# A change to a kernel

A Trainium2 kernel in raw Bass for eight cores. Each change is traced through the code before it is run; then its result is given, and at the end why.

## The inputs

From the reference program:

~~~python
kernel_name = 'mk_seq_postln_d1_jaxref_1024_fc5a3f'
def setup_inputs(seed: int = 0):
    np.random.seed(seed)
    _w = jnp.asarray
    def _L0_attn_setup():
        import jax, jax.numpy as jnp
        import numpy as np
        NUM_HEADS = 16
        key = jax.random.key(seed)
        ks = jax.random.split(key, 9)
        B, L, D = (8, 1024, 1024)
        H, dk, dv = (NUM_HEADS, 64, 64)
        s = 0.02
        return {'x': jax.random.normal(ks[0], (B, L, D), dtype=jnp.float32), 'Wq': jax.random.normal(ks[1], (D, H * dk), dtype=jnp.float32) * s, 'bq': jax.random.normal(ks[2], (H * dk,), dtype=jnp.float32) * s, 'Wk': jax.random.normal(ks[3], (D, H * dk), dtype=jnp.float32) * s, 'bk': jax.random.normal(ks[4], (H * dk,), dtype=jnp.float32) * s, 'Wv': jax.random.normal(ks[5], (D, H * dv), dtype=jnp.float32) * s, 'bv': jax.random.normal(ks[6], (H * dv,), dtype=jnp.float32) * s, 'Wo': jax.random.normal(ks[7], (H * dv, D), dtype=jnp.float32) * s, 'bo': jax.random.normal(ks[8], (D,), dtype=jnp.float32) * s}
    _L0_attn_in = _L0_attn_setup()
    def _L0_ffn_setup():
        import jax, jax.numpy as jnp
        import numpy as np
        EPS = 1e-05
        def _quantize(W):
            gamma = jnp.mean(jnp.abs(W))
            return jnp.clip(jnp.round(W / (gamma + EPS)), -1.0, 1.0)
        key = jax.random.key(seed)
        k_x, k_w1, k_b1, k_w2, k_b2 = jax.random.split(key, 5)
        n_embd = 1024
        d_ff = 4 * n_embd
        B, S = (4, 4096)
        bound1 = 1.0 / np.sqrt(n_embd)
        bound2 = 1.0 / np.sqrt(d_ff)
        x = jax.random.normal(k_x, (B, S, n_embd), dtype=jnp.float32)
        W1 = jax.random.uniform(k_w1, (d_ff, n_embd), jnp.float32, -bound1, bound1)
        b1 = jax.random.uniform(k_b1, (d_ff,), jnp.float32, -bound1, bound1)
        W2 = jax.random.uniform(k_w2, (n_embd, d_ff), jnp.float32, -bound2, bound2)
        b2 = jax.random.uniform(k_b2, (n_embd,), jnp.float32, -bound2, bound2)
        return {'x': x, 'W1': W1, 'b1': b1, 'W2': W2, 'b2': b2}
    _L0_ffn_in = _L0_ffn_setup()
    _d = {
        "L0_attn_x": _L0_attn_in["x"],
        "L0_attn_Wq": _L0_attn_in["Wq"],
        "L0_attn_bq": _L0_attn_in["bq"],
        "L0_attn_Wk": _L0_attn_in["Wk"],
        "L0_attn_bk": _L0_attn_in["bk"],
        "L0_attn_Wv": _L0_attn_in["Wv"],
        "L0_attn_bv": _L0_attn_in["bv"],
        "L0_attn_Wo": _L0_attn_in["Wo"],
        "L0_attn_bo": _L0_attn_in["bo"],
        "L0_ffn_W1": _L0_ffn_in["W1"],
        "L0_ffn_b1": _L0_ffn_in["b1"],
        "L0_ffn_W2": _L0_ffn_in["W2"],
        "L0_ffn_b2": _L0_ffn_in["b2"],
    }
    _x0 = _d["L0_attn_x"]
    _d["L0_attn_x"] = jax.random.normal(jax.random.fold_in(jax.random.key(seed), 1), (2, 8192, 1024), dtype=_x0.dtype)
    del _x0
    return _d
~~~

## The kernel

This version passes the check below. Parts that the changes do not touch are left out, as marked.

~~~python
import numpy as np
import concourse.bass as bass
import concourse.mybir as mybir
from concourse.bass_utils import run_bass_kernel_spmd
from contextlib import ExitStack
F32 = mybir.dt.float32
BF16 = mybir.dt.bfloat16
AF = mybir.ActivationFunctionType
ALU = mybir.AluOpType
AX = mybir.AxisListType
AP = bass.AP
NB = 4
NP = 16
STEPS = 32
QSTEPS = 64
PIECES = 2
BATCH = 4
HSTEPS = NP * STEPS
TOTAL = NB * HSTEPS
DRAIN = 3
PTR = 8
QR = 3
WR = 6
CR = 3
O_AT = 25
SOFT_SCALE = float(2.0 ** -10)
LN_EPS = 1e-5
QN = 4096 * 1024
RECS = 2
NORMS = RECS + 3
NORM_LAG = 3
LN_GAP = 13
def slots_of(group):
    return 64 if group[0] == "f2" else 16
def ffn_groups(h):
    return ([("o", h, t) for t in range(4)] + [("f1", h, i) for i in range(16)]
            + [("f2", h, i) for i in range(4)])
PRO = ([("k", 0, m) for m in range(4)] + [("q", 0, 0)] + [("v", 0, f) for f in range(4)])
HEADS = [[("q", 0, m) for m in range(1, 4)] + [("k", h, m) for h in range(1, 4) for m in range(4)]
         + [("v", h, f) for h in range(1, 4) for f in range(4)]
         + [("q", h, m) for h in range(1, 4) for m in range(4)]] + [ffn_groups(h) for h in range(3)]
ATT = [g for head in HEADS for g in head]
TAIL = ffn_groups(3)
GROUPS = PRO + ATT + TAIL
GIDX = {g: i for i, g in enumerate(GROUPS)}
NPRO, NATT = len(PRO), len(PRO) + len(ATT)
def value_step(p, g):
    if g < 6:
        r = (4, 4, 6, 6, 7, 7)[g]
    elif g == STEPS - 1:
        r = g + 2
    else:
        r = g + 3 if (g + 2) % BATCH == 1 else g + 2
    return STEPS * p + r
def sum_step(p, b):
    return STEPS * p + BATCH * b + BATCH + 1
assert all(value_step(0, g) < g + PTR for g in range(STEPS))
assert all(sum_step(0, g // BATCH) < g + PTR for g in range(STEPS))
VALUES = {}
for unit in range(NB * NP * STEPS):
    VALUES.setdefault(value_step(unit // STEPS, unit % STEPS), []).append((unit // STEPS, unit % STEPS))
SUMS = {sum_step(p, b): (p, b) for p in range(NB * NP) for b in range(STEPS // BATCH)}
def value_count(p, g):
    return STEPS * p + g + 1
def is_switch(group, k):
    return k % 8 == 4 if group[0] == "f2" else k == 8
def plan():
    at = {}
# ... lines 69 to 96 left out
FILL_AT = plan()
FILL = [0] * (TOTAL + DRAIN)
# ... lines 99 to 101 left out
ENDS = {FILL_AT[G][-1]: G for G in range(NPRO, NATT)}
def bank(G):
    if G < NPRO:
        return G % 3, G - 3
    if G < NATT:
        return 0, (G - 1 if G > NPRO else 6)
    i = G - NATT
    return i % 3, (G - 3 if i >= 3 else G - 1 if i == 0 else -1)
def side_plan():
    ends = set(ENDS)
    norm, prep = {}, {}
    def is_free(s, long):
        return not (s in norm or s in ends or s - 1 in ends or s + 1 in ends
                    or s % STEPS in (1, 2) or long and s % STEPS == 0)
    for p in range(NB * NP - 1):
        s = STEPS * (p + 1) + 4
        for k in range(NORMS):
            while not is_free(s, False):
                s += 1
            norm[s] = (p, k)
            s += 1
    s = 6
    for i in range(128):
        if i in (32, 64):
            s += 14
        while not is_free(s, i >= 64) or i >= 64 and s + 1 in norm:
            s += 1
        prep[s] = i
        s += 4 if i < 64 else 3
    return norm, prep
NORM, PREP = side_plan()
NORMED = {p: s for s, (p, k) in NORM.items() if k == NORMS - 1}
assert all(NORMED[NP * h - 1] < HSTEPS * h + O_AT for h in range(1, NB))
THR_AT = {s: i // 32 for s, i in PREP.items() if i in (31, 63)}
PREP_AT = {i: s for s, i in PREP.items()}
def chunk_group(c):
    h, i = c // 48, c % 48
    if i < 16:
        return GIDX["f1", h, i], True
    return GIDX["f2", h, (i - 16) // 8], (i - 16) % 8 == 7
def chunk_inc(c):
    return sum(1 for k in range(c + 1) if not chunk_group(k)[1])
CHUNK_INC = [chunk_inc(c) for c in range(48 * NB)]
STAGED = [g for g in PRO + ATT if g[0] == "q" or (g[0] in "kv" and g[1] >= 1)]
SIDX = {g: i for i, g in enumerate(STAGED)}
def staged_count(n, ring):
    return sum(32 if STAGED[k][0] == "q" else 16 for k in range(n + 1) if k % ring == n % ring)
SR = 3
KV_AT = 11
def build_nc():
    nc = bass.Bass("TRN2", target_bir_lowering=False)
    def dram(name, shape, dtype=F32, kind="ExternalInput"):
        return nc.dram_tensor(name, shape, dtype, kind=kind)
    xh = dram("x", [2048, 1024])
    xth = dram("xT", [NB, 128, 4096])
    wh = {k: dram(n, [128, 8192]) for k, n in (("q", "Wq"), ("k", "Wk"), ("v", "Wv"), ("o", "Wo"))}
# ... lines 158 to 160 left out
    yh = dram("y", [2048, 1024], kind="ExternalOutput")
    wq1h = dram("wq1", [16, 128, 2048], BF16, "Internal")
    wq2h = dram("wq2", [16, 128, 2048], BF16, "Internal")
    qsh = dram("qs", [NB, 64, 8192], BF16, "Internal")
    ksh = dram("ks", [NB, 128, 4096], BF16, "Internal")
    vsh = dram("vs", [NB, 128, 4096], BF16, "Internal")
    gscrh = dram("gscr", [256], F32, "Internal")
    off = [16512]
    def alloc(name, shape, dtype):
        at = off[0]
        nbytes = shape[-1] * (2 if dtype == BF16 else 4)
        off[0] = at + ((nbytes + 31) // 32) * 32
        assert off[0] <= 229344, f"sbuf overflow at {name}: {off[0]}"
        return nc.alloc_sbuf_tensor_at(name, shape, dtype, offset=at)
    K = alloc("K", [128, 4096], BF16)
    V = alloc("V", [128, 4096], BF16)
    ones = alloc("ones", [128, 32], BF16)
    Q = alloc("Q", [128, QR * 1024], BF16)
    PT = alloc("PT", [128, PTR * 1024], BF16)
# ... lines 180 to 184 left out
    x1 = alloc("x1", [128, 4096], F32)
    bo_bc = alloc("bo_bc", [128, 1024], F32)
    b2_bc = alloc("b2_bc", [128, 1024], F32)
    stg = alloc("stg", [128, SR * 1024], BF16)
    Wch = alloc("Wch", [128, CR * 1024], F32)
    tq = alloc("tq", [128, 1024], BF16)
    qout = alloc("qout", [128, 2048], BF16)
    b1c = alloc("b1c", [128, 32], F32)
    bvc = alloc("bvc", [128, 8], F32)
    gcol = alloc("gcol", [128, 64], F32)
    gacc = alloc("gacc", [128, 2], F32)
    grow = alloc("grow", [128, 128], F32)
    gsum = alloc("gsum", [128, 2], F32)
    thr = alloc("thr", [128, 4], F32)
    stats = alloc("stats", [128, 12], F32)
    mv = alloc("mv", [128, 8], F32)
    rstd = alloc("rstd", [128, 4], F32)
    vareps = alloc("vareps", [128, 1], F32)
    mhalf = alloc("mhalf", [128, 1], F32)
    warm = alloc("warm", [1, 16], F32)
    A0 = off[0]
    W = {"k": alloc("Wk_sb", [128, 8192], BF16), "v": alloc("Wv_sb", [128, 8192], BF16)}
    C0 = off[0]
    W["q"] = alloc("Wq_sb", [128, 8192], BF16)
    xT = [alloc(f"xT{i}", [128, 4096], BF16) for i in range(3)]
# ... lines 210 to 212 left out
    Wo = alloc("Wo_sb", [128, 8192], BF16)
# ... lines 214 to 219 left out
    with ExitStack() as es:
        E = es.enter_context
        psS = E(nc.psum_tensor("psS", [128, 2048], F32))
        psO = E(nc.psum_tensor("psO", [128, 1024], F32))
        psF = E(nc.psum_tensor("psF", [128, 1024], F32))
        def sem(name):
            return E(nc.semaphore(name))
        sW = {k: sem(f"sW{k}") for k in "kqvo"}
        sXT = [sem(f"sXT{i}") for i in range(3)]
        sBias, sBias2 = sem("sBias"), sem("sBias2")
        sStg = [sem(f"sStg{i}") for i in range(SR)]
        sQ = [sem(f"sQ{i}") for i in range(QR)]
        sK = [sem(f"sK{i}") for i in range(4)]
        sV = [sem(f"sV{i}") for i in range(4)]
        sRing = [sem(f"sRing{i}") for i in range(WR)]
        sWch = [sem(f"sWch{i}") for i in range(CR)]
        sQw = [sem(f"sQw{i}") for i in range(2)]
        sGs, sGr = sem("sGs"), sem("sGr")
        sX1 = [sem(f"sX1{i}") for i in range(4)]
        sY = [sem(f"sY{i}") for i in range(4)]
        sX1T = [sem(f"sX1T{i}") for i in range(2)]
        pS, pV, pF, pW, pX = sem("pS"), sem("pV"), sem("pF"), sem("pW"), sem("pX")
        pU = sem("pU")
        aExp = sem("aExp")
        vInit, vEv, vO, vRec, vMul = sem("vInit"), sem("vEv"), sem("vO"), sem("vRec"), sem("vMul")
        vHalf, vSwap, vSum = sem("vHalf"), sem("vSwap"), sem("vSum")
        vPrep, vGacc, vX1bf, vLn1, vY = sem("vPrep"), sem("vGacc"), sem("vX1bf"), sem("vLn1"), sem("vY")
# ... lines 247 to 249 left out
        def out_banks(G):
            i = bank(G)[0]
            if i == 0:
                return psF[:, 0:512], psF[:, 512:1024]
            at = (i - 1) * 1024
            return psS[:, at:at + 512], psS[:, at + 512:at + 1024]
        @blk.gpsimd
        def _(e):
            def load_xt(h):
                e.dma_start(xT[h % 3][:, :], AP(xth, h * 524288, [[4096, 128], [1, 4096]])
                            ).then_inc(sXT[h % 3], 16)
            def load_w(k):
                e.dma_start(W[k][:, :], wh[k].ap()[:, :]).then_inc(sW[k], 16)
            e.memset(mhalf[:, :], -0.5).then_inc(gInit, 1)
            load_xt(0)
# ... lines 265 to 269 left out
            def load_x1(h, t):
                if h > 0:
                    e.wait_ge(sY[t], 16 * h)
                e.dma_start(x1[:, t * 1024:t * 1024 + 1024],
                            AP(xh, (h * 512 + t * 128) * 1024, [[1024, 128], [1, 1024]])).then_inc(sX1[t], 16)
            def add_bo(h, t):
                e.wait_ge(sX1[t], 16 * (h + 1))
                e.tensor_tensor(x1[:, t * 1024:t * 1024 + 1024], x1[:, t * 1024:t * 1024 + 1024],
                                bo_bc[:, :], ALU.add).then_inc(gBo, 1)
            def add_b2(h, t):
                e.wait_ge(vLn1, 4 * h + t + 1)
                e.tensor_tensor(x1[:, t * 1024:t * 1024 + 1024], x1[:, t * 1024:t * 1024 + 1024],
                                b2_bc[:, :], ALU.add).then_inc(gB2, 1)
            def inverse_std(t):
                inverse[0] += 1
                e.wait_ge(vMv, inverse[0])
                if inverse[0] > 1:
                    e.wait_ge(gRstd, inverse[0] - 1)
                e.tensor_scalar(vareps[:, :], mv[:, 2 * t + 1:2 * t + 2], LN_EPS, None, ALU.add).then_inc(gVar, 1)
                e.wait_ge(gVar, inverse[0])
                e.tensor_tensor(rstd[:, t:t + 1], vareps[:, :], mhalf[:, :], ALU.pow).then_inc(gRstd, 1)
# ... lines 291 to 293 left out
            for s in range(TOTAL):
# ... lines 295 to 297 left out
                    inverse_std(GROUPS[ENDS[s]][2] - 1)
                    inverse_std(GROUPS[ENDS[s]][2])
                if s in ENDS:
                    kind, h, i = GROUPS[ENDS[s]]
                    if (kind, h, i) == ("q", 0, 3):
                        e.wait_ge(pF, ENDS[s] + 1)
                        load_xt(3)
                    if (kind, h, i) == ("k", 3, 3):
                        e.wait_ge(pF, ENDS[s] + 1)
                        e.dma_start(Wo[:, :], wh["o"].ap()[:, :]).then_inc(sW["o"], 16)
                        for t in range(4):
                            load_x1(0, t)
                        for t in range(4):
                            add_bo(0, t)
                    if kind == "o":
                        add_b2(h, i)
# ... lines 314 to 324 left out
        def _(e):
            e.dma_start(bk_bc[:, :], AP(bkh, 0, [[0, 128], [1, 1024]])).then_inc(sBias, 16)
            e.dma_start(bq_bc[:, :], AP(bqh, 0, [[0, 128], [1, 1024]])).then_inc(sBias, 16)
            e.dma_start(bvc[:, :], bvh.ap()[:, :]).then_inc(sBias, 16)
            e.dma_start(b1c[:, :], b1h.ap()[:, :]).then_inc(sBias, 16)
            def store_stage(G):
                kind, h, m = GROUPS[G]
                e.wait_ge(vEv, 2 * G + 2)
                n = SIDX[kind, h, m]
                at = (n % SR) * 1024
# ... lines 335 to 345 left out
            def load_q(p):
                h, j = p // 8, p % 8
                n = SIDX["q", h, j // 2]
                e.wait_ge(sStg[n % SR], staged_count(n, SR))
                if p >= QR:
                    e.wait_ge(pS, QSTEPS * (p - QR + 1))
                for par in range(2):
                    e.dma_start(Q[64 * par:64 * par + 64, (p % QR) * 1024:(p % QR) * 1024 + 1024],
                                AP(qsh, h * 524288 + j * 1024, [[8192, 64], [1, 1024]])).then_inc(sQ[p % QR], 16)
            def load_kv(h, m):
                p = NP * h - 1
# ... lines 357 to 362 left out
                e.dma_start(K[:, m * 1024:m * 1024 + 1024],
                            AP(ksh, h * 524288 + m * 1024, [[4096, 128], [1, 1024]])).then_inc(sK[m], 16)
                e.wait_ge(pV, value_count(p, 8 * m + 7))
                e.dma_start(AP(V, m * 128, [[4096, 128], [512, 8], [1, 128]]),
                            AP(vsh, h * 524288 + m * 128, [[4096, 128], [512, 8], [1, 128]])).then_inc(sV[m], 16)
            def load_chunk(c):
                if c >= WR:
                    G, ends = chunk_group(c - WR)
                    if ends:
                        e.wait_ge(pF, G + 1)
                    else:
                        e.wait_ge(pW, CHUNK_INC[c - WR])
                else:
                    e.wait_ge(pF, GIDX["q", 3, 3] + 1)
                i = c % 48
                if i < 16:
                    e.dma_start(ring[c % WR][:, :], AP(wq1h, i * 262144, [[2048, 128], [1, 2048]])
                                ).then_inc(sRing[c % WR], 16)
                else:
                    e.dma_start(ring[c % WR][:, :], AP(wq2h, (i % 16) * 262144, [[2048, 128], [1, 2048]])
                                ).then_inc(sRing[c % WR], 16)
            def prep_load(i):
                if i >= CR:
                    e.wait_ge(vPrep, i - CR + 1)
                src = w1h if i % 64 < 32 else w2h
                e.dma_start(Wch[:, (i % CR) * 1024:(i % CR) * 1024 + 1024],
                            AP(src, (i % 32 // 2) * 262144 + (i % 2) * 1024, [[2048, 128], [1, 1024]])
                            ).then_inc(sWch[i % CR], 16)
            def prep_store(i):
                e.wait_ge(vPrep, i + 1)
                dst = wq1h if i % 64 < 32 else wq2h
                e.dma_start(AP(dst, (i % 32 // 2) * 262144 + (i % 2) * 1024, [[2048, 128], [1, 1024]]),
                            qout[:, (i % 2) * 1024:(i % 2) * 1024 + 1024]).then_inc(sQw[i % 2], 16)
            def threshold(w):
                e.wait_ge(vGacc, w + 1)
                e.dma_start(AP(gscrh, 128 * w, [[1, 128], [1, 1]]), gacc[:, w:w + 1]).then_inc(sGs, 16)
                e.wait_ge(sGs, 16 * (w + 1))
                e.dma_start(grow[:, :], AP(gscrh, 128 * w, [[0, 128], [1, 128]])).then_inc(sGr, 16)
            def transpose_x1(h, t):
                e.wait_ge(vX1bf, 4 * h + t + 1)
                e.dma_start_transpose(AP(x1T, t * 128, [[4096, 128], [512, 8], [1, 128]]),
                                      x1bf[t % 2][:, :]).then_inc(sX1T[t % 2], 16)
            def store_y(h, t):
                e.wait_ge(vY, 4 * h + t + 1)
                e.dma_start(AP(yh, (h * 512 + t * 128) * 1024, [[1024, 128], [1, 1024]]),
                            x1[:, t * 1024:t * 1024 + 1024]).then_inc(sY[t], 16)
# ... lines 409 to 411 left out
            e.wait_ge(pS, 1)
            e.dma_start(bo_bc[:, :], AP(boh, 0, [[0, 128], [1, 1024]])).then_inc(sBias2, 16)
            e.dma_start(b2_bc[:, :], AP(b2h, 0, [[0, 128], [1, 1024]])).then_inc(sBias2, 16)
            for i in range(CR):
                prep_load(i)
            chunk = 0
            for s in range(TOTAL):
                if s in ENDS:
                    G = ENDS[s]
# ... lines 421 to 428 left out
                if s in PREP:
                    i = PREP[s]
                    if i + CR < 128:
                        prep_load(i + CR)
                    if i >= 64:
                        prep_store(i)
                if s in THR_AT:
                    threshold(THR_AT[s])
                if s % QSTEPS == 20 and 2 <= s // QSTEPS + 1 < NB * 8:
                    load_q(s // QSTEPS + 1)
                if (s - KV_AT) % 8 == 0 and KV_AT <= (s + STEPS) % HSTEPS < KV_AT + STEPS:
                    h = (s + STEPS) // HSTEPS
                    if 1 <= h < NB:
                        load_kv(h, ((s + STEPS) % HSTEPS - KV_AT) // 8)
                while chunk < 48 * NB:
# ... lines 444 to 448 left out
                        last = FILL_AT[G][15 if i < 16 else (i - 16) % 8 * 8 + 7]
                    else:
                        last = ENDS_OF["q", 3, 3]
                    if max(last, PREP_AT[65 + 2 * min(chunk, 31)]) > s:
                        break
                    if chunk < 48:
                        e.wait_ge(sQw[0], 16 * min(chunk + 1, 32))
                        e.wait_ge(sQw[1], 16 * min(chunk + 1, 32))
                    load_chunk(chunk)
                    chunk += 1
            for t in range(4):
                transpose_x1(NB - 1, t)
            while chunk < 48 * NB:
                load_chunk(chunk)
# ... lines 463 to 468 left out
        def _(e):
            def group_wait(G, second):
                prev = bank(G)[1]
                if prev >= 0:
                    e.wait_ge(vEv, 2 * prev + 1 + second)
            def proj_operands(G, tile, kc, lo, hi):
                kind, h, i = GROUPS[G]
                w, x = W[kind], xT[h % 3]
                if kind == "v":
                    at = kc * 1024 + (2 * i + tile) * 128
                    return w[lo:hi, at:at + 128], x[lo:hi, kc * 512:kc * 512 + 512]
                at = kc * 1024 + tile * 512
                return x[lo:hi, kc * 512 + i * 128:kc * 512 + i * 128 + 128], w[lo:hi, at:at + 512]
            def out_operands(G, tile, m, lo, hi):
                t, at = GROUPS[G][2], m * 1024 + tile * 512
                return A2[lo:hi, m * 512 + t * 128:m * 512 + t * 128 + 128], Wo[lo:hi, at:at + 512]
            def ffn1_operands(G, tile, kc, lo, hi):
                _, h, i = GROUPS[G]
                at = tile * 1024 + kc * 128
                return ring[(48 * h + i) % WR][lo:hi, at:at + 128], x1T[lo:hi, kc * 512:kc * 512 + 512]
            def ffn2_operands(G, tile, oc, lo, hi):
                _, h, i = GROUPS[G]
                c = 48 * h + 16 + 8 * i + oc // 4
                at = oc * 512 + (i // 2 * 2 + tile) * 128
                return hT[lo:hi, at:at + 128], ring[c % WR][lo:hi, (oc % 4) * 512:(oc % 4) * 512 + 512]
            OPERANDS = {"k": proj_operands, "q": proj_operands, "v": proj_operands, "o": out_operands,
                        "f1": ffn1_operands, "f2": ffn2_operands}
            def group_inputs(G):
                kind, h, i = GROUPS[G]
                if kind in "kqv" and (i == 0 or G == NPRO):
                    e.wait_ge(sXT[h % 3], 16 * (h // 3 + 1))
                    e.wait_ge(sW[kind], 16)
                if kind == "o":
                    if i == 0:
                        e.wait_ge(sW["o"], 16)
                    e.wait_ge(vMul, NP * h + 4 * i + 4)
                if kind == "f1":
                    if i == 0:
                        e.wait_ge(sX1T[0], 32 * (h + 1))
                        e.wait_ge(sX1T[1], 32 * (h + 1))
                    c = 48 * h + i
                    e.wait_ge(sRing[c % WR], 16 * (c // WR + 1))
                if kind == "f2" and i == 0:
                    e.wait_ge(vEv, 2 * G)
            def chunk_input(G, oc):
                _, h, i = GROUPS[G]
                c = 48 * h + 16 + 8 * i + oc // 4
                e.wait_ge(sRing[c % WR], 16 * (c // WR + 1))
            switches = [0]
            def filler_slots(G):
                kind = GROUPS[G][0]
                n = slots_of(GROUPS[G])
                X, Y = out_banks(G)
                def pair(kc, outs):
                    w = 128 // PIECES
                    for c in range(PIECES):
                        for upper in range(2):
                            tile, out = outs[upper]
                            lo = 64 * upper
                            st, mv_ = OPERANDS[kind](G, tile, kc, lo, lo + 64)
                            last = e.matmul(out[w * c:w * c + w, :], st[:, w * c:w * c + w], mv_,
                                            start=(k == 0), stop=(k == n - 1), tile_position=(lo, w * c))
                    return last
                group_inputs(G)
                for k in range(n):
                    if kind == "f2":
                        c, u = k // 8, k % 8
                        kc, side = 4 * c + u % 4, (u // 4 + c) % 2
                        if u == 0:
                            chunk_input(G, kc)
                    else:
                        kc, side = k % 8, k // 8
                    if is_switch(GROUPS[G], k):
                        e.wait_ge(pX, switches[0])
                    if k == 0:
                        group_wait(G, 1)
                    last = pair(kc, ((0, X), (1, Y)) if side == 0 else ((1, Y), (0, X)))
                    if k == n - 1:
                        last.then_inc(pF, 1)
                    elif is_switch(GROUPS[G], k + 1):
                        switches[0] += 1
                        last.then_inc(pX, 1)
                    elif kind == "f2" and k % 8 == 7:
                        last.then_inc(pW, 1)
                    yield
            def whole_group(G):
                kind = GROUPS[G][0]
                n = slots_of(GROUPS[G]) // 2
                X, Y = out_banks(G)
                group_inputs(G)
                for kc in range(n):
                    if kind == "f2" and kc % 4 == 0:
                        chunk_input(G, kc)
                    for tile, out in enumerate((X, Y)):
                        if kc == 0:
                            group_wait(G, tile)
                        st, mv_ = OPERANDS[kind](G, tile, kc, 0, 128)
                        mm = e.matmul(out, st, mv_, start=(kc == 0), stop=(kc == n - 1))
                    if kc == n - 1:
                        mm.then_inc(pF, 1)
                    elif kind == "f2" and kc % 4 == 3:
                        mm.then_inc(pW, 1)
            def filler():
                for G in range(NPRO, NATT):
                    yield from filler_slots(G)
            def scores(s):
                p, g = s // STEPS, s % STEPS
                h, pq = p // NP, s // QSTEPS
                if s % QSTEPS == 0:
                    e.wait_ge(sQ[pq % QR], 32 * (pq // QR + 1))
                if p % NP == 0 and h >= 1 and g % 8 == 0:
                    e.wait_ge(sK[g // 8], 16 * h)
                if s == 0:
                    e.wait_ge(vEv, 2 * NPRO)
                if s >= 2:
                    e.wait_ge(aExp, s - 1)
                at, q = (s % 2) * 1024, (pq % QR) * 1024 + (p % 2) * 512
                w = 128 // PIECES
                for c in range(PIECES):
                    for u in range(2):
                        k = g * 128 + w * c
                        last = e.matmul(psS[w * c:w * c + w, at + 512 * u:at + 512 * u + 512],
                                        K[64 * u:64 * u + 64, k:k + w], Q[64 * u:64 * u + 64, q:q + 512],
                                        start=True, stop=True, tile_position=(64 * u, w * c))
                last.then_inc(pS, 1)
            def values(p, g):
                h, m, fb = p // NP, g // 8, g % 8
                if g == 0 and p == 0:
                    e.wait_ge(vInit, 2)
                if g == 0 and p >= 1:
                    e.wait_ge(vO, p)
                if p % NP == 0 and h >= 1 and fb == 0:
                    e.wait_ge(sV[m], 16 * h)
                if p == NB * NP - 1 and g >= 30:
                    e.wait_ge(aExp, STEPS * p + g + 1)
                def weights(u, odd, half):
                    at = ((STEPS * p + g) % PTR) * 1024 + odd * 512 + half * 256
                    return PT[64 * u:64 * u + 64, at:at + 256]
                for odd in range(2):
                    v = fb * 512 + (2 * m + odd) * 64
                    for half in range(2):
                        for u in range(2):
                            last = e.matmul(psO[64 * half:64 * half + 64, 512 * u:512 * u + 256],
                                            V[64 * u:64 * u + 64, v:v + 64], weights(u, odd, half),
                                            start=(g == 0 and odd == 0), stop=(g == STEPS - 1 and odd == 1),
                                            tile_position=(64 * u, 64 * half), skip_group_check=True)
                last.then_inc(pV, 1)
            def sums(p, b):
                if p == NB * NP - 1 and b == STEPS // BATCH - 1:
                    e.wait_ge(aExp, STEPS * (p + 1))
                for g in range(BATCH * b, BATCH * b + BATCH):
                    for half in range(2):
                        for odd in range(2):
                            to = 64 * half + 32 * odd
                            at = ((STEPS * p + g) % PTR) * 1024 + odd * 512 + half * 256
                            last = e.matmul(psO[to:to + 32, 256:512], ones[:, :], PT[:, at:at + 256],
                                            start=False, stop=(g == STEPS - 1),
                                            tile_position=(0, to), skip_group_check=True)
                last.then_inc(pU, 1)
            for G in range(NPRO):
                whole_group(G)
# ... lines 630 to 644 left out
        def _(e):
            e.wait_ge(vInit, 1)
            e.activation(warm[0:1, 8:16], warm[0:1, 0:8], AF.Exp)
            for s in range(TOTAL):
                e.activation(PT[:, (s % PTR) * 1024:(s % PTR) * 1024 + 1024],
                             psS[:, (s % 2) * 1024:(s % 2) * 1024 + 1024], AF.Exp, scale=SOFT_SCALE
                             ).then_inc(aExp, 1).wait_op(pS, s + 1, "sem-ge")
        @blk.vector
        def _(e):
            own = [0]
            def done(ins):
                own[0] += 1
                ins.then_inc(vOwn, 1)
                e.wait_ge(vOwn, own[0])
            e.memset(warm[0:1, 0:8], 0.0).then_inc(vInit, 1)
            e.memset(ones[:, :], 1.0).then_inc(vInit, 1)
            def evacuate(G):
                kind, h, i = GROUPS[G]
                X, Y = out_banks(G)
                e.wait_ge(pF, G + 1)
                for tile, ps in enumerate((X, Y)):
                    if kind in "kqv":
                        n, at = SIDX.get((kind, h, i)), i * 1024 + tile * 512
                        if n is None:
                            dst = K[:, at:at + 512] if kind == "k" else V[:, at:at + 512]
                        else:
                            if n >= SR and tile == 0:
                                e.wait_ge(sStg[n % SR], staged_count(n - SR, SR))
                            dst = stg[:, (n % SR) * 1024 + tile * 512:(n % SR) * 1024 + tile * 512 + 512]
                        if kind == "v":
                            ins = e.tensor_scalar(dst, ps, bvc[:, 2 * i + tile:2 * i + tile + 1], None, ALU.add)
                        else:
                            bias = bk_bc if kind == "k" else bq_bc
                            ins = e.tensor_tensor(dst, ps, bias[:, tile * 512:tile * 512 + 512], ALU.add)
                    elif kind == "o":
                        if tile == 0:
                            e.wait_ge(gBo, 4 * h + i + 1)
                        at = i * 1024 + tile * 512
                        ins = e.tensor_tensor(x1[:, at:at + 512], ps, x1[:, at:at + 512], ALU.add)
                    elif kind == "f1":
                        oc = 2 * i + tile
                        ins = e.tensor_scalar(hT[:, oc * 512:oc * 512 + 512], ps, b1c[:, oc:oc + 1], 0.0,
                                              ALU.add, ALU.max)
                    else:
                        t = i // 2 * 2 + tile
                        if i % 2 == 0:
                            e.wait_ge(gB2, 4 * h + t + 1)
                        at = t * 1024 + (i % 2) * 512
                        ins = e.tensor_tensor(x1[:, at:at + 512], ps, x1[:, at:at + 512], ALU.add)
                    ins.then_inc(vEv, 1)
                if kind == "o":
                    moments(G, i)
                if kind == "f2" and i % 2 == 1:
                    moments(G, i - 1)
                    moments(G, i)
            def moments(G, t):
                e.wait_ge(vEv, 2 * G + 2)
                e.bn_stats(stats[:, 0:6], x1[:, t * 1024:t * 1024 + 512])
                done(e.bn_stats(stats[:, 6:12], x1[:, t * 1024 + 512:t * 1024 + 1024]))
                e.bn_aggr(mv[:, 2 * t:2 * t + 2], stats[:, :]).then_inc(vMv, 1)
                moved[0] += 1
                e.wait_ge(vMv, moved[0])
            moved, normed = [0], [0]
            def norm1(h, t):
                normed[0] += 1
                e.wait_ge(gRstd, normed[0])
                k = 2 * h + t // 2
                if k >= 1:
                    e.wait_ge(sX1T[t % 2], 16 * k)
                x = x1[:, t * 1024:t * 1024 + 1024]
                e.tensor_scalar(x1bf[t % 2][:, :], x, mv[:, 2 * t:2 * t + 1], rstd[:, t:t + 1],
                                ALU.subtract, ALU.mult).then_inc(vX1bf, 1)
                e.wait_ge(vX1bf, 4 * h + t + 1)
                e.tensor_scalar(x, x, mv[:, 2 * t:2 * t + 1], rstd[:, t:t + 1],
                                ALU.subtract, ALU.mult).then_inc(vLn1, 1)
            def norm2(h, t):
                normed[0] += 1
                e.wait_ge(gRstd, normed[0])
                x = x1[:, t * 1024:t * 1024 + 1024]
                e.tensor_scalar(x, x, mv[:, 2 * t:2 * t + 1], rstd[:, t:t + 1],
                                ALU.subtract, ALU.mult).then_inc(vY, 1)
            def normalize(G):
                kind, h, i = GROUPS[G]
                if kind == "o":
                    norm1(h, i)
                elif kind == "f2" and i % 2 == 1:
                    norm2(h, i - 1)
                    norm2(h, i)
            def prepare(i):
                c = (i % CR) * 1024
                q = (i % 2) * 1024
                e.wait_ge(sWch[i % CR], 16 * (i // CR + 1))
                if i < 64:
                    e.reduce_sum(gcol[:, i:i + 1], Wch[:, c:c + 1024], AX.X, apply_absolute_value=True
                                 ).then_inc(vPrep, 1)
                    if i % 32 == 31:
                        w = i // 32
                        e.wait_ge(vPrep, i + 1)
                        e.reduce_sum(gacc[:, w:w + 1], gcol[:, 32 * w:32 * w + 32], AX.X).then_inc(vGacc, 1)
                    return
                w = i % 64 // 32
                e.wait_ge(vPrep, i)
                if i >= 66:
                    e.wait_ge(sQw[i % 2], 16 * ((i - 64) // 2))
                done(e.tensor_scalar(tq[:, :], Wch[:, c:c + 1024], thr[:, 2 * w + 1:2 * w + 2], None, ALU.is_lt))
                e.scalar_tensor_tensor(qout[:, q:q + 1024], Wch[:, c:c + 1024], thr[:, 2 * w:2 * w + 1], tq[:, :],
                                       ALU.is_gt, ALU.subtract).then_inc(vPrep, 1)
            def threshold(w):
                e.wait_ge(sGr, 16 * (w + 1))
                done(e.reduce_sum(gsum[:, w:w + 1], grow[:, :], AX.X))
                c1, c2 = 0.5 / QN, 0.5 * LN_EPS
                e.tensor_scalar(thr[:, 2 * w:2 * w + 1], gsum[:, w:w + 1], c1, c2, ALU.mult, ALU.add)
                done(e.tensor_scalar(thr[:, 2 * w + 1:2 * w + 2], gsum[:, w:w + 1], -c1, -c2, ALU.mult, ALU.add))
            def take_sums(p):
                e.wait_ge(pV, value_count(p, STEPS - 1))
                if p >= 1:
                    e.wait_ge(vMul, p)
                e.wait_ge(pU, STEPS // BATCH * (p + 1))
                e.tensor_copy(o_sb[:, :], psO[:, 0:512]).then_inc(vHalf, 1)
                e.wait_ge(vHalf, p + 1)
                e.tensor_tensor(o_sb[:, 0:256], psO[:, 512:768], o_sb[:, 0:256], ALU.add).then_inc(vO, 1)
            def swap_quarters(p):
                e.wait_ge(vO, p + 1)
                for q in range(4):
                    a, b = 32 * q, 32 * (q ^ 1)
                    e.tensor_copy(t_sb[a:a + 32, :], o_sb[b:b + 32, 256:512]).then_inc(vSwap, 1)
            def add_quarters(p):
                e.wait_ge(vSwap, 4 * (p + 1))
                e.tensor_tensor(u_sb[:, :], o_sb[:, 256:512], t_sb[:, :], ALU.add).then_inc(vSum, 1)
            def invert(p, k):
                e.wait_ge(vSum, p + 1)
                c = k * (256 // RECS)
                e.reciprocal(rec[:, c:c + 256 // RECS], u_sb[:, c:c + 256 // RECS]).then_inc(vRec, 1)
            def divide(p):
                e.wait_ge(vRec, RECS * (p + 1))
                e.tensor_tensor(AP(A2, (p % NP) * 32, [[4096, 128], [512, 8], [1, 32]]),
                                o_sb[:, 0:256], rec[:, :], ALU.mult).then_inc(vMul, 1)
            def normalize_queries(p, k):
                if k == 0:
                    swap_quarters(p)
                elif k == 1:
                    add_quarters(p)
                elif k < RECS + 2:
                    invert(p, k - 2)
                else:
                    divide(p)
            e.wait_ge(sBias, 4 * 16)
            for G in range(NPRO):
                evacuate(G)
            thr_due = {}
            for s in range(TOTAL):
                p, r = s // STEPS - 1, s % STEPS
                if s in ENDS:
                    evacuate(ENDS[s])
                if s - NORM_LAG in ENDS:
                    normalize(ENDS[s - NORM_LAG])
                if r == 2 and p >= 0:
                    take_sums(p)
                if s in NORM:
                    normalize_queries(*NORM[s])
                if s in PREP:
                    prepare(PREP[s])
                    if s in THR_AT:
                        thr_due[s + 11] = THR_AT[s]
                if s in thr_due:
                    threshold(thr_due[s])
            p = NB * NP - 1
            take_sums(p)
            for k in range(NORMS):
                normalize_queries(p, k)
            for G in range(NATT, len(GROUPS)):
                evacuate(G)
                normalize(G)
    return nc
ENDS_OF = {GROUPS[G]: s for s, G in ENDS.items()}
# ... lines 820 to 822 left out
    def f32(a):
        return np.ascontiguousarray(np.asarray(a, dtype=np.float32))
    def rows(w):
        return f32(f32(w).reshape(8, 128, 1024).transpose(1, 0, 2).reshape(128, 8192))
    x = f32(L0_attn_x).reshape(16384, 1024)
    def parted(w):
        return f32(w).reshape(-1, 2, 32, 8, 2).transpose(0, 1, 4, 3, 2).reshape(-1, 1024)
# ... lines 830 to 846 left out
~~~

## The check

Each version is built for the chip and then run in the instruction-level simulator with its race detector on. The run must end, and the outputs must be finite and agree with the reference within bounds. A version can fail by a data race, a semaphore race, a deadlock, NaN or inf, wrong values, a read of memory that it has not written, or a refusal by the build. The simulator fills memory that was never written with NaN and refuses most reads of bytes that still belong to an earlier tile.

## Change 1, to the kernel above

~~~diff
--- before.py
+++ after.py
@@ -21,7 +21,8 @@
 PTR = 8
 QR = 3
 WR = 6
-CR = 3
+CR = 4
+QO = 8
 O_AT = 25
 SOFT_SCALE = float(2.0 ** -10)
 LN_EPS = 1e-5
@@ -31,13 +32,14 @@
 NORM_LAG = 3
 LN_GAP = 13
 def slots_of(group):
-    return 64 if group[0] == "f2" else 16
+    return 64 if group[0] == "f2" else 1 if group[0] == "t" else 16
 def ffn_groups(h):
     return ([("o", h, t) for t in range(4)] + [("f1", h, i) for i in range(16)]
             + [("f2", h, i) for i in range(4)])
 PRO = ([("k", 0, m) for m in range(4)] + [("q", 0, 0)] + [("v", 0, f) for f in range(4)])
 HEADS = [[("q", 0, m) for m in range(1, 4)] + [("k", h, m) for h in range(1, 4) for m in range(4)]
-         + [("v", h, f) for h in range(1, 4) for f in range(4)]
+         + [("t", 0, 0)] + [("v", 1, f) for f in range(4)] + [("v", 2, f) for f in range(4)] + [("t", 0, 1)]
+         + [("v", 3, f) for f in range(4)]
          + [("q", h, m) for h in range(1, 4) for m in range(4)]] + [ffn_groups(h) for h in range(3)]
 ATT = [g for head in HEADS for g in head]
 TAIL = ffn_groups(3)
@@ -109,6 +111,7 @@
     return i % 3, (G - 3 if i >= 3 else G - 1 if i == 0 else -1)
 def side_plan():
     ends = set(ENDS)
+    ends_of = {GROUPS[G]: s for s, G in ENDS.items()}
     norm, prep = {}, {}
     def is_free(s, long):
         return not (s in norm or s in ends or s - 1 in ends or s + 1 in ends
@@ -122,18 +125,20 @@
             s += 1
     s = 6
     for i in range(128):
-        if i in (32, 64):
-            s += 14
+        if i == 64:
+            s = max(s, ends_of["t", 0, 0] + 2)
         while not is_free(s, i >= 64) or i >= 64 and s + 1 in norm:
             s += 1
         prep[s] = i
-        s += 4 if i < 64 else 3
+        s += 3
     return norm, prep
 NORM, PREP = side_plan()
 NORMED = {p: s for s, (p, k) in NORM.items() if k == NORMS - 1}
 assert all(NORMED[NP * h - 1] < HSTEPS * h + O_AT for h in range(1, NB))
-THR_AT = {s: i // 32 for s, i in PREP.items() if i in (31, 63)}
 PREP_AT = {i: s for s, i in PREP.items()}
+for w, (summed, used) in enumerate(((31, 64), (63, 96))):
+    at = next(s for s, G in ENDS.items() if GROUPS[G] == ("t", 0, w))
+    assert PREP_AT[summed] + 4 <= at < PREP_AT[used]
 def chunk_group(c):
     h, i = c // 48, c % 48
     if i < 16:
@@ -164,7 +169,6 @@
     qsh = dram("qs", [NB, 64, 8192], BF16, "Internal")
     ksh = dram("ks", [NB, 128, 4096], BF16, "Internal")
     vsh = dram("vs", [NB, 128, 4096], BF16, "Internal")
-    gscrh = dram("gscr", [256], F32, "Internal")
     off = [16512]
     def alloc(name, shape, dtype):
         at = off[0]
@@ -188,13 +192,12 @@
     stg = alloc("stg", [128, SR * 1024], BF16)
     Wch = alloc("Wch", [128, CR * 1024], F32)
     tq = alloc("tq", [128, 1024], BF16)
-    qout = alloc("qout", [128, 2048], BF16)
+    qout = alloc("qout", [128, QO * 1024], BF16)
     b1c = alloc("b1c", [128, 32], F32)
     bvc = alloc("bvc", [128, 8], F32)
     gcol = alloc("gcol", [128, 64], F32)
     gacc = alloc("gacc", [128, 2], F32)
-    grow = alloc("grow", [128, 128], F32)
-    gsum = alloc("gsum", [128, 2], F32)
+    ones32 = alloc("ones32", [128, 128], F32)
     thr = alloc("thr", [128, 4], F32)
     stats = alloc("stats", [128, 12], F32)
     mv = alloc("mv", [128, 8], F32)
@@ -233,8 +236,7 @@
         sV = [sem(f"sV{i}") for i in range(4)]
         sRing = [sem(f"sRing{i}") for i in range(WR)]
         sWch = [sem(f"sWch{i}") for i in range(CR)]
-        sQw = [sem(f"sQw{i}") for i in range(2)]
-        sGs, sGr = sem("sGs"), sem("sGr")
+        sQw = [sem(f"sQw{i}") for i in range(QO)]
         sX1 = [sem(f"sX1{i}") for i in range(4)]
         sY = [sem(f"sY{i}") for i in range(4)]
         sX1T = [sem(f"sX1T{i}") for i in range(2)]
@@ -301,10 +303,14 @@
                     kind, h, i = GROUPS[ENDS[s]]
                     if (kind, h, i) == ("q", 0, 3):
                         e.wait_ge(pF, ENDS[s] + 1)
-                        load_xt(3)
+                        for c in range(8):
+                            e.dma_start(xT[0][:, 512 * c:512 * c + 512],
+                                        AP(xth, 3 * 524288 + 512 * c, [[4096, 128], [1, 512]])).then_inc(sXT[0], 16)
                     if (kind, h, i) == ("k", 3, 3):
                         e.wait_ge(pF, ENDS[s] + 1)
-                        e.dma_start(Wo[:, :], wh["o"].ap()[:, :]).then_inc(sW["o"], 16)
+                        for c in range(16):
+                            e.dma_start(Wo[:, 512 * c:512 * c + 512], wh["o"].ap()[:, 512 * c:512 * c + 512]
+                                        ).then_inc(sW["o"], 16)
                         for t in range(4):
                             load_x1(0, t)
                         for t in range(4):
@@ -392,12 +398,7 @@
                 e.wait_ge(vPrep, i + 1)
                 dst = wq1h if i % 64 < 32 else wq2h
                 e.dma_start(AP(dst, (i % 32 // 2) * 262144 + (i % 2) * 1024, [[2048, 128], [1, 1024]]),
-                            qout[:, (i % 2) * 1024:(i % 2) * 1024 + 1024]).then_inc(sQw[i % 2], 16)
-            def threshold(w):
-                e.wait_ge(vGacc, w + 1)
-                e.dma_start(AP(gscrh, 128 * w, [[1, 128], [1, 1]]), gacc[:, w:w + 1]).then_inc(sGs, 16)
-                e.wait_ge(sGs, 16 * (w + 1))
-                e.dma_start(grow[:, :], AP(gscrh, 128 * w, [[0, 128], [1, 128]])).then_inc(sGr, 16)
+                            qout[:, (i % QO) * 1024:(i % QO) * 1024 + 1024]).then_inc(sQw[i % QO], 16)
             def transpose_x1(h, t):
                 e.wait_ge(vX1bf, 4 * h + t + 1)
                 e.dma_start_transpose(AP(x1T, t * 128, [[4096, 128], [512, 8], [1, 128]]),
@@ -432,8 +433,6 @@
                         prep_load(i + CR)
                     if i >= 64:
                         prep_store(i)
-                if s in THR_AT:
-                    threshold(THR_AT[s])
                 if s % QSTEPS == 20 and 2 <= s // QSTEPS + 1 < NB * 8:
                     load_q(s // QSTEPS + 1)
                 if (s - KV_AT) % 8 == 0 and KV_AT <= (s + STEPS) % HSTEPS < KV_AT + STEPS:
@@ -452,8 +451,8 @@
                     if max(last, PREP_AT[65 + 2 * min(chunk, 31)]) > s:
                         break
                     if chunk < 48:
-                        e.wait_ge(sQw[0], 16 * min(chunk + 1, 32))
-                        e.wait_ge(sQw[1], 16 * min(chunk + 1, 32))
+                        for i in (2 * min(chunk, 31), 2 * min(chunk, 31) + 1):
+                            e.wait_ge(sQw[i % QO], 16 * (i // QO + 1))
                     load_chunk(chunk)
                     chunk += 1
             for t in range(4):
@@ -496,11 +495,11 @@
             def group_inputs(G):
                 kind, h, i = GROUPS[G]
                 if kind in "kqv" and (i == 0 or G == NPRO):
-                    e.wait_ge(sXT[h % 3], 16 * (h // 3 + 1))
+                    e.wait_ge(sXT[h % 3], 144 if h == 3 else 16)
                     e.wait_ge(sW[kind], 16)
                 if kind == "o":
                     if i == 0:
-                        e.wait_ge(sW["o"], 16)
+                        e.wait_ge(sW["o"], 256)
                     e.wait_ge(vMul, NP * h + 4 * i + 4)
                 if kind == "f1":
                     if i == 0:
@@ -519,6 +518,14 @@
                 kind = GROUPS[G][0]
                 n = slots_of(GROUPS[G])
                 X, Y = out_banks(G)
+                if kind == "t":
+                    w = GROUPS[G][2]
+                    e.wait_ge(vInit, 3)
+                    e.wait_ge(vGacc, w + 1)
+                    group_wait(G, 1)
+                    e.matmul(X[:, 0:1], ones32[:, :], gacc[:, w:w + 1], start=True, stop=True).then_inc(pF, 1)
+                    yield
+                    return
                 def pair(kc, outs):
                     w = 128 // PIECES
                     for c in range(PIECES):
@@ -528,6 +535,10 @@
                             st, mv_ = OPERANDS[kind](G, tile, kc, lo, lo + 64)
                             last = e.matmul(out[w * c:w * c + w, :], st[:, w * c:w * c + w], mv_,
                                             start=(k == 0), stop=(k == n - 1), tile_position=(lo, w * c))
+                            if k == 0 and c == 0 and bank(G)[1] >= 0:
+                                last.wait_op(vEv, 2 * bank(G)[1] + 1 + tile, "sem-ge")
+                            if c == 0 and is_switch(GROUPS[G], k):
+                                last.wait_op(pX, switches[0], "sem-ge")
                     return last
                 group_inputs(G)
                 for k in range(n):
@@ -538,10 +549,6 @@
                             chunk_input(G, kc)
                     else:
                         kc, side = k % 8, k // 8
-                    if is_switch(GROUPS[G], k):
-                        e.wait_ge(pX, switches[0])
-                    if k == 0:
-                        group_wait(G, 1)
                     last = pair(kc, ((0, X), (1, Y)) if side == 0 else ((1, Y), (0, X)))
                     if k == n - 1:
                         last.then_inc(pF, 1)
@@ -580,8 +587,6 @@
                     e.wait_ge(sK[g // 8], 16 * h)
                 if s == 0:
                     e.wait_ge(vEv, 2 * NPRO)
-                if s >= 2:
-                    e.wait_ge(aExp, s - 1)
                 at, q = (s % 2) * 1024, (pq % QR) * 1024 + (p % 2) * 512
                 w = 128 // PIECES
                 for c in range(PIECES):
@@ -590,6 +595,8 @@
                         last = e.matmul(psS[w * c:w * c + w, at + 512 * u:at + 512 * u + 512],
                                         K[64 * u:64 * u + 64, k:k + w], Q[64 * u:64 * u + 64, q:q + 512],
                                         start=True, stop=True, tile_position=(64 * u, w * c))
+                        if s >= 2 and c == 0:
+                            last.wait_op(aExp, s - 1, "sem-ge")
                 last.then_inc(pS, 1)
             def values(p, g):
                 h, m, fb = p // NP, g // 8, g % 8
@@ -658,10 +665,18 @@
                 e.wait_ge(vOwn, own[0])
             e.memset(warm[0:1, 0:8], 0.0).then_inc(vInit, 1)
             e.memset(ones[:, :], 1.0).then_inc(vInit, 1)
+            e.memset(ones32[:, :], 1.0).then_inc(vInit, 1)
             def evacuate(G):
                 kind, h, i = GROUPS[G]
                 X, Y = out_banks(G)
                 e.wait_ge(pF, G + 1)
+                if kind == "t":
+                    c1, c2 = 0.5 / QN, 0.5 * LN_EPS
+                    e.tensor_scalar(thr[:, 2 * i:2 * i + 1], X[:, 0:1], c1, c2, ALU.mult, ALU.add).then_inc(vEv, 1)
+                    e.tensor_scalar(thr[:, 2 * i + 1:2 * i + 2], X[:, 0:1], -c1, -c2, ALU.mult, ALU.add
+                                    ).then_inc(vEv, 1)
+                    e.wait_ge(vEv, 2 * G + 2)
+                    return
                 for tile, ps in enumerate((X, Y)):
                     if kind in "kqv":
                         n, at = SIDX.get((kind, h, i)), i * 1024 + tile * 512
@@ -732,7 +747,7 @@
                     norm2(h, i)
             def prepare(i):
                 c = (i % CR) * 1024
-                q = (i % 2) * 1024
+                q = (i % QO) * 1024
                 e.wait_ge(sWch[i % CR], 16 * (i // CR + 1))
                 if i < 64:
                     e.reduce_sum(gcol[:, i:i + 1], Wch[:, c:c + 1024], AX.X, apply_absolute_value=True
@@ -744,17 +759,11 @@
                     return
                 w = i % 64 // 32
                 e.wait_ge(vPrep, i)
-                if i >= 66:
-                    e.wait_ge(sQw[i % 2], 16 * ((i - 64) // 2))
+                if i >= 64 + QO:
+                    e.wait_ge(sQw[i % QO], 16 * ((i - 64) // QO))
                 done(e.tensor_scalar(tq[:, :], Wch[:, c:c + 1024], thr[:, 2 * w + 1:2 * w + 2], None, ALU.is_lt))
                 e.scalar_tensor_tensor(qout[:, q:q + 1024], Wch[:, c:c + 1024], thr[:, 2 * w:2 * w + 1], tq[:, :],
                                        ALU.is_gt, ALU.subtract).then_inc(vPrep, 1)
-            def threshold(w):
-                e.wait_ge(sGr, 16 * (w + 1))
-                done(e.reduce_sum(gsum[:, w:w + 1], grow[:, :], AX.X))
-                c1, c2 = 0.5 / QN, 0.5 * LN_EPS
-                e.tensor_scalar(thr[:, 2 * w:2 * w + 1], gsum[:, w:w + 1], c1, c2, ALU.mult, ALU.add)
-                done(e.tensor_scalar(thr[:, 2 * w + 1:2 * w + 2], gsum[:, w:w + 1], -c1, -c2, ALU.mult, ALU.add))
             def take_sums(p):
                 e.wait_ge(pV, value_count(p, STEPS - 1))
                 if p >= 1:
@@ -791,7 +800,6 @@
             e.wait_ge(sBias, 4 * 16)
             for G in range(NPRO):
                 evacuate(G)
-            thr_due = {}
             for s in range(TOTAL):
                 p, r = s // STEPS - 1, s % STEPS
                 if s in ENDS:
@@ -804,10 +812,6 @@
                     normalize_queries(*NORM[s])
                 if s in PREP:
                     prepare(PREP[s])
-                    if s in THR_AT:
-                        thr_due[s + 11] = THR_AT[s]
-                if s in thr_due:
-                    threshold(thr_due[s])
             p = NB * NP - 1
             take_sums(p)
             for k in range(NORMS):
~~~

### Trace

1. The diff in order.
 - `CR = 4`, `QO = 8`: Wch ring of 4, qout ring of 8.
 - `slots_of` and `HEADS`: two new one-slot groups, `("t",0,0)` before the `v` groups of heads 1 and 2, and `("t",0,1)` after them.
 - `side_plan`: prep steps 3 apart, prep 64 after the end of `t0`; asserts replace `THR_AT`.
 - DRAM `gscr`, `grow`, `gsum`, `sGs`, `sGr` and both `threshold` functions go; `ones32` comes; `sQw` becomes 8 semaphores.
 - `load_xt(3)` becomes 8 DMAs, the Wo load 16 DMAs; waits become 144 and 256.
 - `filler_slots`: a `t` branch; `group_wait(G, 1)` and the `pX` wait move onto matmuls as `wait_op`.
 - `scores`: the `aExp` wait moves onto matmuls.
 - vector: memset of `ones32`, a `t` branch in `evacuate`, new qout indexing.

2. Space. qout grows from 4096 to 16384 bytes per partition, Wch from 12288 to 16384, and `ones32` (512) replaces `grow` (512). Growth is near 16 KiB. Several allocations are left out, so no total can be formed.

3. Wch ring. `prep_load(i)` waits `vPrep >= i - CR + 1`; load 4 reuses slot 0 and waits for 1, the completion of prepare(0). `prepare(i)` waits `16 * (i // CR + 1)`: i=4 needs 32 on `sWch[0]`, i=127 needs 512 on `sWch[3]`, which has had 32 loads. One load per slot is in flight. Counts agree.

4. qout ring. prepare(72) uses slot 0 and waits `sQw[0] >= 16`, the store of 64. prepare(127) waits `sQw[7] >= 16*7=112`, stores 71 to 119. Chunk 0 waits stores for i=0,1: `sQw[0]`, `sQw[1]` at 16, where 64 % 8 = 0 maps correctly. Chunk 31 waits i=62,63: `sQw[6]`, `sQw[7]` at 128, the eighth store of each. Closed.

5. Split loads. `sXT[0]` holds 16 from `load_xt(0)` and gains 8·16=128: 144 is the full count. `sW["o"]` receives 16·16=256. A full count needs every DMA landed, so sharing the semaphore leaves no partial state that passes.

6. Threshold inputs. The `t` matmul waits `vInit >= 3` for `ones32`, `vGacc >= w+1` for `gacc[:, w]`, and `group_wait(G, 1)`, that is `vEv >= 2*prev+2`, for the bank. All-ones stationary [128,128] against a [128,1] moving operand gives the sum over partitions on every partition, in `psF[:,0:1]`. Every printed operand is SBUF fp32 and the output is PSUM fp32. The factors c1, c2 match the old ones.

7. Threshold reads. `evacuate` for `t` waits `pF >= G+1`, increments `vEv` twice (2G+1 and 2G+2), and waits 2G+2 before returning. prepare(64) and prepare(96) run after it, by the assert `at < PREP_AT[used]`. The vector side is ordered. Could the PE wait for gacc deadlock? The assert `PREP_AT[summed] + 4 <= at` puts the reduction earlier in the vector loop, so no cycle shows. Placement of one-slot groups by `plan` is left out.

8. `scores`. The wait `aExp >= s-1` is now on both c == 0 matmuls. The c == 1 matmuls follow in the queue, and the Trainium skill's TensorE page says MATMULs start and complete in program order; only LDWEIGHTS is pulled ahead. The weights are K, guarded by the separate `sK` wait. The later `values` and `sums` matmuls take PT as moving operand, so they too stay behind the gated matmul. Nothing is lost here.

9. `pX` at a switch. For k == 8 both c == 0 matmuls wait `pX >= switches[0]`, and the rest follow in order. At k == 0 `is_switch` is false, so no matmul carries two waits. Equivalent to the removed line.

10. Group start. Removed: `group_wait(G, 1)`, meaning `vEv >= 2*prev+2` before any write. New: `last.wait_op(vEv, 2 * bank(G)[1] + 1 + tile, "sem-ge")` on c == 0. For k=0 the order is `((0, X), (1, Y))`, so the first matmul into X waits only for 2·prev+1 and the first into Y for 2·prev+2. Is that enough? For an ordinary prev the first `vEv` increment comes from the instruction that reads X and the second from the one that reads Y; each half is free once its own reader is done. For ordinary groups it holds.

11. Does it hold when prev is a `t` group? After `("t",0,0)` comes `("v",1,0)`, and `bank(G)` for an attention group returns `(0, G - 1)`, so prev is `t` and both use psF. The evacuation of `t` is two instructions, and both read X:
 `e.tensor_scalar(thr[:, 2*i:2*i+1], X[:, 0:1], c1, c2, ...).then_inc(vEv, 1)` and
 `e.tensor_scalar(thr[:, 2*i+1:2*i+2], X[:, 0:1], -c1, -c2, ...).then_inc(vEv, 1)`.
 The first takes `vEv` to 2·prev+1. At that value the matmul of `v` into `X[0:64, :]` with `start` may go, while the second `tensor_scalar` still has to read `X[:, 0:1]`. The write covers column 0 of partitions 0-63, which that read takes.

12. Is there another edge from that second read to PE? `group_inputs` for `("v",1,0)` waits `sXT[1] >= 16` and `sW["v"] >= 16`, both DMA loads from long before. `scores` waits `aExp`, and ScalarE waits only `pS`. `values` waits `vO` only at g == 0, once in 32 steps. The wait for 2·prev+2 sits on the Y matmul, behind the X matmul in the queue. Only a `vO` wait falling between the two groups could cover it; `plan` is left out, but the second site, `("t",0,1)` before `("v",3,0)`, would need the same coincidence (its `sXT[0] >= 144` comes from loads issued long before, the last of them behind the wait on `pF` of q03). The old `group_wait(G, 1)` was the line that ordered it.

13. Consequence on the chip: the Trainium skill's PSUM page says a TensorE write and a VectorE access to one bank and quadrant at once collide, and readers get wrong data. In the simulator with the detector it is an unordered write and read of the same PSUM bytes.

14. Remaining places. `STAGED` excludes `t`, so `SIDX` is unchanged apart from order; the `v` groups keep theirs. `normalize` ignores `t`. How the left-out lines of the sync loop treat a `t` end is not shown.

15. Weighing. Rings, DMA counts and schedule asserts close. The one open fault is the first matmul after each `t` group, released by `vEv` at 2·prev+1 while the second threshold instruction still reads bank X. The forecast is a data race on psF at the first `v` group after a `t` group; an unseen space or scheduling refusal is the lesser alternative.

Verdict before the run: it fails with a data race (chance of passing: 10 in 100).

### Result

The version failed with a data race.

~~~text
PsumBankConflict: PSUM bank conflict (core 0): PE WRITE(psF) and the earlier DVE READ(psF) both use PSUM bank 6, partitions 0-31, and nothing orders them: the earlier instruction is DVE instruction #151 and engine PE is only synchronized with DVE instructions through #150.
Prior Instruction I-47283 : DVE TensorScalarPtr out=[dt.float32@thr_65_set+1:[[4, 128], [1, 1]]] in=[dt.float32@psF_set:[[1024, 128], [1, 1]], -0.00000011920928955078125, -0.000005] op0=AluOpType.mult reverse0=False op1=AluOpType.add reverse1=False apply_transpose=False is_tensor_scalar_addr=False is_scalar_tensor_tensor=False is_tensor_tensor_scan=False negate_second_output=False  update:S[vEv]++1
Current Instruction I-5892 :  PE Matmult wait:S[vEv]>=49 out=[dt.float32@psF_set:[[1024, 64], [1, 512]]] in=[dt.bfloat16@xT1_76_set:[[4096, 64], [1, 512]], dt.bfloat16@Wv_sb_73_set:[[8192, 64], [1, 64]]] start_tensor_calc=True stop_tensor_calc=False tile_size=(64, 64) tile_position=(0, 0) 
~~~

## Trying a fix

Steps 10 to 12 of the trace found this fault. `("t", 0, 0)` is group 24, so the PE wait `S[vEv]>=49` is 2·24+1. DVE #151 is the second `tensor_scalar`, with scale -0.000000119 and update `S[vEv]++1` to 50. The unordered write is the first `v` matmul into bank 6.

~~~diff
--- before.py
+++ after.py
@@ -537,5 +537,6 @@
                                             start=(k == 0), stop=(k == n - 1), tile_position=(lo, w * c))
                             if k == 0 and c == 0 and bank(G)[1] >= 0:
-                                last.wait_op(vEv, 2 * bank(G)[1] + 1 + tile, "sem-ge")
+                                both = GROUPS[bank(G)[1]][0] == "t"
+                                last.wait_op(vEv, 2 * bank(G)[1] + (2 if both else 1 + tile), "sem-ge")
                             if c == 0 and is_switch(GROUPS[G], k):
                                 last.wait_op(pX, switches[0], "sem-ge")
~~~

After either `t` group the first X matmul now waits for 2·prev+2, 50 at the first site, so both threshold reads precede the write. Ordinary groups keep their separate waits for X and Y. No count or allocation changes, and the vector engine reaches 2·prev+2 without needing the next group, so no cycle arises. The main risk is a later fault that the first one hid, in the split loads, the qout ring or the left-out schedule. Chance of passing: 85 in 100.

The patched version passed the check.

The run confirms that the patched version, which was not run on a chip, has no race left that the detector reports, at either `t` group. The patch cures the fault: both threshold reads are counted before X is written. It gives up only an early release of X after a `t` group, which was never safe. The tail's `whole_group` needs no mending, since none of its groups follows a `t` group.

## Why change 1 failed

The deciding rule is in the code: a count may release half a bank pair only when every read of that half has been counted or is ordered before the next write by another edge. The `t` evacuation adds its first count with a read of X still to come. Before the change `group_wait(G, 1)` stood ahead of the first matmul of either half and waited for both counts, so it did not matter which instruction read which half.

A chip could be harmed too: as step 13 states, TensorE and VectorE on one bank and quadrant at once collide and readers get wrong data. The matmul could also overwrite column 0 before the second threshold is formed.

The trace in hindsight. Steps 10 and 11 decided it.

Two immaterial false statements. Step 12: "ScalarE waits only `pS`"; it also waits `vInit` at 1 once at the start. Step 14: "unchanged apart from order"; the order of `STAGED` is unchanged as well. Step 8 is also incomplete: the `sK` wait guards K only from head 1 on, and head 0's K is ordered by the `vEv` wait at `s == 0`.

The ring and count numbers recount correctly: 512, 112, 128, 144, 256.

Step 12 left open whether a `vO` wait falls between the groups, since `plan` is left out; the failing run settles that none covers the first site. That run stopped there, so whether the second site, after `("t",0,1)`, would also have raced is not shown; the patched version gives it the same wait and passed. Step 2's space doubt is settled, since the program was built and simulated.

To carry over. When one wait for a whole evacuation is split into per-half counts, check for every kind of predecessor group that each count is raised only after the last read of that half, or that another edge orders the read before the write; an evacuation whose two instructions both read the first half breaks the premise.
